# A change to a kernel

A Trainium2 kernel in raw Bass. Each change is traced through the code before it is run; then its result is given, and at the end why.

## The inputs

From the reference program:

~~~python
kernel_name = 'mk_gnn_preln_d4_gnn_r64_c1bc0d'
~~~

The reference program's inputs, by name, type and shape:

~~~text
x: float32 [100000, 128]
src: int32 [25000]
dst: int32 [25000]
edge_attr_128: float32 [25000, 128]
edge_type_9: int32 [25000]
L0_gnn_W_neigh1: float32 [128, 128]
L0_gnn_W_self1: float32 [128, 128]
L0_gnn_b_self1: float32 [128]
L0_gnn_W_neigh2: float32 [128, 128]
L0_gnn_W_self2: float32 [128, 128]
L0_gnn_b_self2: float32 [128]
L0_gnn_W_neigh3: float32 [128, 128]
L0_gnn_W_self3: float32 [128, 128]
L0_gnn_b_self3: float32 [128]
L1_gnn_W_O: float32 [128, 128]
L1_gnn_b_O: float32 [128]
L1_gnn_W_I: float32 [128, 128]
L1_gnn_b_I: float32 [128]
L1_gnn_W_S: float32 [128, 128]
L1_gnn_b_S: float32 [128]
L1_gnn_gamma: float32 [128]
L1_gnn_beta: float32 [128]
L2_gnn_W_msg: float32 [128, 128]
L2_gnn_b_msg: float32 [128]
L2_gnn_edge_embed: float32 [9, 128]
L2_gnn_W_ih: float32 [384, 128]
L2_gnn_W_hh: float32 [384, 128]
L2_gnn_b_ih: float32 [384]
L2_gnn_b_hh: float32 [384]
L3_gnn_W: float32 [128, 128]
L3_gnn_b: float32 [128]
~~~

## The kernel

This version passes the check below. Parts that the changes do not touch are left out, as marked.

~~~python
from contextlib import ExitStack
import concourse.bass as bass
from concourse import mybir
F32 = mybir.dt.float32
BF16 = mybir.dt.bfloat16
F16 = mybir.dt.float16
I32 = mybir.dt.int32
ALU = mybir.AluOpType
ACT = mybir.ActivationFunctionType
AX = mybir.AxisListType
D = 128
TILE = 4
ROWS = TILE * 128
EP = 125
# ... lines 15 to 17 left out
CHUNKS = 4
KEY_BITS = 11
KEY = 1 << KEY_BITS
def sweep(eng, first, n, last, body, unroll=4, back=3, ahead=3, special=1):
    together(eng, [(first, n, last, special, body)], unroll, back, ahead)
def together(eng, parts, unroll=4, back=3, ahead=3):
# ... lines 24 to 26 left out
        for first, n, last, _, body in parts:
# ... lines 28 to 38 left out
def slot_value(g, s, slots=4):
    return (g - s) * (16 // slots) + 16
class Net:
    def __init__(self, nc, ctx, N, E):
        self.nc, self.ctx, self.N, self.E = nc, ctx, N, E
    def sb(self, name, shape, dt=F32):
        return self.ctx.enter_context(self.nc.sbuf_tensor(name, shape, dt))
    def sem(self, name):
        return self.ctx.enter_context(self.nc.semaphore(name))
# ... lines 48 to 55 left out
    def sems(self, name, n):
        return [self.sem(f"{name}{k}") for k in range(n)]
# ... lines 58 to 73 left out
class Weights:
    def __init__(self, nc, m, a):
# ... lines 76 to 108 left out
        self.raw = early.enter_context(nc.sbuf_tensor("weights_raw", [128, len(mats), D], F32))
        self.bmsg = early.enter_context(nc.sbuf_tensor("bmsg_rows", [TYPES, D], F32))
        self.rest = [early.enter_context(nc.sbuf_tensor(f"embed_rest{k}", [TYPES, D], F32)) for k in range(3)]
# ... lines 112 to 120 left out
        for k, (_, ap, part) in enumerate(self.mats):
            act.dma_start(self.raw[:, k, :], ap[part * D:(part + 1) * D, :]).then_inc(self.s_in, 16)
        for k, (_, ap, part) in enumerate(self.cols):
# ... lines 124 to 128 left out
    def landed(self, eng):
        eng.wait_ge(self.s_in, 16 * (len(self.mats) + len(self.cols) + 4))
# ... lines 131 to 178 left out
class Phase:
    def __init__(self, m, name):
        self.m, self.name, self.stack, self.used, self.padded = m, name, ExitStack(), [], []
    def sb(self, name, shape, dt=F32):
        return self.stack.enter_context(self.m.nc.sbuf_tensor(f"{self.name}_{name}", shape, dt))
    def slots(self, name, shape, dt=F32, count=4):
        return [self.sb(f"{name}_{k}", shape, dt) for k in range(count)]
# ... lines 186 to 188 left out
    def sems(self, name, count=4):
        return [self.sem(f"{name}_{k}") for k in range(count)]
# ... lines 191 to 196 left out
class Flow:
    def __init__(self, eng, has, m=None):
        self.eng, self.has, self.m = eng, has, m
# ... lines 200 to 204 left out
    def after(self, sem, g):
        if self.has(g):
            self.wait(sem, g + 1)
    def landed(self, sems, g, v, per=16):
        if self.has(g):
            q = len(sems)
            self.wait(sems[v % q], (g - v % q) * (per // q) + per)
def edge_slots(P, *names):
    whole = [P.slots(name, [128, TILE, D]) for name in names]
    P.padded += [t[96:128] for w in whole for t in w]
    return [x for w in whole for x in (w, [t[0:EP] for t in w])]
def gathered(P, *names, width=D, count=4):
    whole = [P.slots(name, [128, TILE, width], count=count) for name in names]
    return [x for w in whole for x in (w, [t[0:EP] for t in w])]
# ... lines 219 to 224 left out
def edge_rows(table, i):
    return table[bass.ds(i * ROWS, ROWS), :].rearrange("(p c) f -> p c f", c=TILE)
# ... lines 227 to 229 left out
def finish(eng, sems, n, per=16):
    for v, sem in enumerate(sems):
        eng.wait_ge(sem, per * len(range(v, n, len(sems))))
class DenseFirst:
    def __init__(self, nc, m, a, P, first_group, n):
        N = m.N
        x_dram = a["x"]
        sb, groups = P.sb, -(-N // ROWS)
# ... lines 238 to 253 left out
        s_x, s_xr = P.sems("d1_x_in"), P.sems("d1_x_again")
# ... lines 255 to 257 left out
        s_h0, s_a1, s_a2, s_h, s_g = (P.sem("d1_" + k) for k in ("h0T", "a1T", "a2T", "hT", "g"))
# ... lines 259 to 420 left out
def beside(nc, m, a, P, chunk, sync=None, vector=None, gpsimd=None, tensor=None, sync_once=None, sync_end=None, vector_end=None,
           gpsimd_end=None):
    groups = -(-m.N // ROWS)
    first = chunk * groups // CHUNKS
# ... lines 425 to 430 left out
        def _(sp):
            if sync_once:
                sync_once(sp)
            sweeps(sp, dense.sync, sync, first_other=True)
            dense.stored(sp)
            if sync_end:
                sync_end(sp)
        @block.vector
        def _(dve):
            sweeps(dve, dense.vector, vector)
            if vector_end:
                vector_end(dve)
        @block.scalar
        def _(act):
            sweeps(act, dense.scalar, None)
        @block.gpsimd
        def _(pool):
            if gpsimd:
                gpsimd(pool)
            if gpsimd_end:
                gpsimd_end(pool)
        @block.tensor
        def _(pe):
            sweeps(pe, dense.tensor, tensor)
class EdgeLists:
    def __init__(self, nc, m):
        T, self.TC = m.E // EP, m.E // EP // 2
        self.nc, self.T, self.stack = nc, T, ExitStack()
        def sb(name, shape):
            return self.stack.enter_context(nc.sbuf_tensor("el_" + name, shape, I32))
        self.rows = [[sb(f"{k}{c}", [self.TC, EP]) for c in range(2)] for k in ("dst", "src", "typ", "prev")]
        self.key_rows, self.any_src = sb("key_rows", [128, EG]), sb("any_src", [EP, T])
        self.s_prev, self.s_src, self.s_ld, self.s_kl = (m.sem("el_" + k) for k in ("prev", "src", "rows", "key_rows"))
# ... lines 464 to 466 left out
        T, TC, r = self.T, self.TC, self.rows
# ... lines 468 to 476 left out
    def landed(self, eng, times=1):
        eng.wait_ge(self.s_ld, 16 * 9 * times)
        eng.wait_ge(self.s_kl, 16 * 2 * times)
def order_edges(nc, m, a, weights, lists):
    E = m.E
    T = E // EP
# ... lines 483 to 488 left out
    m.edge["ea"] = nc.dram_tensor("sorted_edge_attr", [E + 128 - EP, D], F32, kind="Internal").ap()
    m.ea_copied = 16 * (COPIES + 1)
    m.s_ea = m.nc.alloc_semaphore("edge_attr_copied")
    with Phase(m, "order") as P:
# ... lines 493 to 498 left out
            def _(sp):
                sp.dma_start(d[:], a["dst"].rearrange("(p t) -> p t", p=EP)).then_inc(s_d, 16)
                sp.dma_start(b[:], a["dst"][SPAN - 1:SPAN - 1 + (EP - 1) * SPAN].rearrange("(p t) -> p t", t=SPAN)[:, 0:2]).then_inc(s_d, 16)
                lists.sources(sp, a)
                sp.wait_ge(lists.s_prev, 1)
                lists.load(sp, a)
            @block.scalar
            def _(act):
                weights.load(act)
            @block.gpsimd
            def _(pool):
                nc.gpsimd.memset(lists.rows[3][0][0:1, :], -1).then_inc(lists.s_prev, 1)
                weights.constants(pool)
# ... lines 512 to 522 left out
            def _(pe):
                pe.wait_ge(weights.s_ms, 6)
                pe.wait_ge(s_v, 3)
                nc.tensor.matmul(m.bank[0][0:1, 0:1], total[:], m.ones[0:EP, 0:1], start=True, stop=False)
                nc.tensor.matmul(m.bank[0][0:1, 0:1], blate[:], m.ones[0:EP - 1, 0:1], start=False, stop=True).then_inc(s_t, 1)
# ... lines 528 to 537 left out
        s_l, s_r, s_k, s_p, s_q, s_a, s_e, s_o = (P.sem("r_" + k) for k in ("cols", "raw", "keys", "ones", "rank", "all", "ea", "out"))
# ... lines 539 to 611 left out
def edge_tables(nc, m):
    N, E = m.N, m.E
    T = E // EP
    TC = T // 2
    m.T, m.TC = T, TC
# ... lines 617 to 624 left out
    m.before = m.sb("before", [EP, TILE, EG])
# ... lines 626 to 628 left out
    m.i_dst = m.sb("i_dst", [128, T], I32)
# ... lines 630 to 633 left out
    m.VT = nc.dram_tensor("values", [T * 128, D], F32, kind="Internal").ap()
    m.XD = nc.dram_tensor("x_of_dst", [T * 128, D], F32, kind="Internal").ap()
# ... lines 636 to 643 left out
def edges_setup(nc, m, a, weights, lists):
    N, E = m.N, m.E
    T = E // EP
# ... lines 647 to 653 left out
    def sb(name, shape, dt=F32):
        return keep.enter_context(nc.sbuf_tensor("es_" + name, shape, dt))
# ... lines 656 to 668 left out
    ccorr, before = m.ccorr, m.before
# ... lines 670 to 697 left out
    with nc.Block() as block:
        @block.sync
        def _(sp):
            weights.embeddings(sp)
        @block.scalar
        def _(act):
            weights.keep(act)
            act.wait_ge(s_v, 8)
            for c in range(2):
                for k, table in ((0, m.KD), (1, m.KS), (2, m.KT)):
                    act.dma_start(table[c * TC:(c + 1) * TC, :], rf[k][c][:]).then_inc(s_st, 16)
            act.wait_ge(s_st, 16 * 6)
# ... lines 710 to 732 left out
        def _(dve):
            def count(i, u, has):
# ... lines 735 to 808 left out
            nc.vector.tensor_copy(m.i_dst[0:EP], cdst[:]).then_inc(s_v, 1)
# ... lines 810 to 819 left out
            nc.vector.tensor_scalar(dhi_i[:], m.i_dst[0:EP], 8, None, ALU.logical_shift_right).then_inc(s_v, 1)
            nc.vector.tensor_scalar(dlo_i[:], m.i_dst[0:EP], LOW - 1, None, ALU.bitwise_and).then_inc(s_v, 1)
# ... lines 822 to 830 left out
            groups = T // TILE
# ... lines 832 to 848 left out
        def _(pe):
            def count(i, u, has):
# ... lines 851 to 853 left out
                for c in range(TILE):
                    first = isinstance(i, int) and i == 0 and c == 0
# ... lines 856 to 887 left out
    with Phase(m, "positions") as P:
        s_ext, s_pg = P.sem("rows_125_126"), P.sems("stored")
        def store_positions(pool):
            def body(i, u, f):
                f.landed(s_pg, i - 4, u, 64)
                for c in range(TILE):
                    pool.indirect_dma_start(out=NODES.rearrange("n (k o) -> (n k) o", o=1), out_offset=index_of(i_position, i, c),
                                            in_=posf[:, i * TILE + c:i * TILE + c + 1], in_offset=None, bounds_check=2 * LOW * NH - 1, oob_is_err=False)\
                        .then_inc(s_pg[u], 16)
# ... lines 897 to 902 left out
        beside(nc, m, a, P, 0, gpsimd=store_positions, gpsimd_end=lambda pool: finish(pool, s_pg, n, 64), sync_once=fill,
               sync_end=lambda sp: sp.wait_ge(s_ext, 16 * 3))
    with Phase(m, "lookup") as P:
        s_lk, s_cp, s_f = P.sems("got"), P.sem("copied"), P.sem("table_rows")
        got = P.slots("row", [128, TILE, 2])
        def look_up(pool):
            def body(i, u, f):
                f.after(s_cp, i - 4)
                gather(pool, f, i_row, i, u, NODES, got, s_lk)
            every(pool, n, body)
        def copy(dve):
            def body(i, u, has):
                if has(i - 1):
                    v = (u - 1) % 4
                    f = Flow(dve, has)
                    f.landed(s_lk, i - 1, v, 64)
                    nc.vector.tensor_copy(tb[:, bass.ds((i - 1) * TILE, TILE)], got[v][0:EP, :, 1])
                    nc.vector.tensor_copy(m.inv_s[0:EP, bass.ds((i - 1) * TILE, TILE)], got[v][0:EP, :, 0]).then_inc(s_cp, 1)
# ... lines 921 to 933 left out
            nc.vector.scalar_tensor_tensor(m.i_src2[0:EP], csrc[:], 2.0, hi_f[:], ALU.mult, ALU.add).then_inc(s_f, 1)
        beside(nc, m, a, P, 1, vector=copy, vector_end=table_rows, gpsimd=look_up)
# ... lines 936 to 943 stand in the diff
def gather(pool, f, index, i, u, table, rows, landed):
    for c in range(TILE):
        pool.indirect_dma_start(out=rows[u][:, c, :], out_offset=None, in_=table, in_offset=index_of(index, i, c)).then_inc(landed[u], 16)
def scatter(pool, f, index, i, u, table, rows, landed):
    for c in range(TILE):
        pool.indirect_dma_start(out=table, out_offset=index_of(index, i, c), in_=rows[u][:, c, :], in_offset=None,
                                bounds_check=table.shape[0] - 1, oob_is_err=False).then_inc(landed[u], 16)
def value_tiles(m, i):
    return m.VT[bass.ds(i * ROWS, ROWS), :].rearrange("(p c) f -> p c f", c=TILE)
def turned(table, i):
    return table[bass.ds(i * 128, 128), :]
def first_last_sums(nc, m, V, i):
    for c in range(TILE):
        last = nc.tensor.matmul(m.bank[7][:, bass.ds((i * TILE + c) * 2, 2)], V[0:EP, c, :],
# ... lines 958 to 964 stand in the diff
        X = [[P.sb(f"rows{k}{c}", [TC, D]) for c in range(2)] for k in range(2)]
        R = [P.sb(f"shared{k}", [T // TILE, TILE * D]) for k in range(2)]
        s_hl, s_t, s_x, s_m, s_r, s_out = (P.sem(k) for k in ("hl", "turned", "rows", "summed", "shared", "out"))
        with nc.Block() as block:
            @block.vector
            def _(dve):
                nc.vector.tensor_copy(HL[:].rearrange("p k t -> p t k"), m.bank[7][:, 0:2 * T].rearrange("p (t k) -> p t k", k=2))\
                  .then_inc(s_hl, 1)
                for k in range(2):
                    for c in range(2):
                        dve.wait_ge(s_t, 2 * k + c + 1)
                        nc.vector.tensor_copy(X[k][c][:], m.bank[2 * k + c][0:TC, 0:D]).then_inc(s_x, 1)
# ... lines 977 to 980 left out
            def _(pe):
# ... lines 982 to 985 left out
                pe.wait_ge(s_x, 4)
# ... lines 987 to 994 left out
            def _(sp):
                table = m.VT.rearrange("(i p c) f -> p i (c f)", p=128, c=TILE)
                for k in range(2):
# ... lines 998 to 1003 stand in the diff
        self.st = P.slots(name + "_st", [128, tiles, 6])
        self.mv = P.slots(name + "_mv", [128, tiles, 2])
        self.sd = P.slots(name + "_sd", [128, tiles])
        self.rs = P.slots(name + "_rs", [128, tiles])
        self.nb = P.slots(name + "_nb", [128, tiles])
        self.s_st, self.s_mv, self.s_sd, self.s_rs, self.s_nb = (P.sem(f"{name}_{k}") for k in ("st", "mv", "sd", "rs", "nb"))
    def stats(self, dve, f, i, v, rows, np_=EP):
        nc = self.nc
        for j, r in enumerate(rows):
            last = nc.vector.bn_stats(self.st[v][0:np_, j, :], r)
        last.then_inc(self.s_st, 1)
        Flow(dve, f.has, self.m).after(self.s_st, i)
        for j in range(self.tiles):
            last = nc.vector.bn_aggr(self.mv[v][0:np_, j, :], self.st[v][0:np_, j, :])
        last.then_inc(self.s_mv, 1)
    def root(self, f, i, v, np_=EP):
        f.after(self.s_mv, i)
        self.nc.scalar.activation(self.sd[v][0:np_, :], self.mv[v][0:np_, :, 1], ACT.Sqrt, bias=self.m.col["eps"][0:np_, :])\
            .then_inc(self.s_sd, 1)
    def finish(self, f, i, v, np_=EP):
        nc = self.nc
        f.after(self.s_sd, i)
        nc.vector.reciprocal(self.rs[v][0:np_, :], self.sd[v][0:np_, :]).then_inc(self.s_rs, 1)
        f.after(self.s_rs, i)
        nc.vector.scalar_tensor_tensor(self.nb[v][0:np_, :], self.mv[v][0:np_, :, 0], -1.0, self.rs[v][0:np_, :], ALU.mult, ALU.mult)\
            .then_inc(self.s_nb, 1)
    def relu(self, out, rows, v, first=0, np_=EP):
        for j, r in enumerate(rows):
            k = first + j
# ... lines 1033 to 1039 stand in the diff
        hs_whole, hs = edge_slots(P, "h_src")
        hsT, a1T, a2T = P.slots("h_srcT", [128, EG]), P.slots("a1T", [128, EG]), P.slots("a2T", [128, EG])
        a1_whole, a1, a2_whole, a2 = edge_slots(P, "a1", "a2")
        ln = Norm(nc, m, P, TILE)
        krow, khits = P.slots("krow", [128, EG]), P.sb("khits", [EP, EG])
        within, total = (P.sb(k, [EP, m.T]) for k in ("within", "total"))
        s_kr, s_c, s_fin, s_ext = P.sems("krow"), P.sem("counts"), P.sem("finish"), P.sem("ext")
        s_g = P.sems("got")
        s_vo, s_1o, s_2o = (P.sems(k) for k in ("v_out", "a1_out", "a2_out"))
        s_h, s_T, s_hsT, s_hl = (P.sem(k) for k in ("h", "T", "hsT", "firstlast"))
        s_m1, s_a1T, s_m2, s_a2T, s_b1, s_a1, s_b2, s_a2 = (P.sem(k) for k in ("m1", "a1T", "m2", "a2T", "b1", "a1", "b2", "a2"))
        bS, b1, b2, r1, r2 = m.bank[0:2], m.bank[2], m.bank[3], m.bank[4], m.bank[5]
        P.s_pad = P.sem("pads")
        with nc.Block() as block:
            @block.gpsimd
            def _(pool):
                def body(i, u, f):
# ... lines 1057 to 1062 stand in the diff
                    if f.has(i - 4):
                        f.wait(s_c, (i - 3) * TILE)
                    kd = m.KD.rearrange("t p -> (t p)")[bass.ds(i * EG, EG)].rearrange("(a n) -> a n", a=1)
                    sp.dma_start(krow[u][:], kd.to_broadcast([128, EG])).then_inc(s_kr[u], 16)
                def body(i, u, has):
# ... lines 1068 to 1070 left out
                    if has(i - 4):
                        f.after(s_a1, i - 4)
                        sp.dma_start(edge_rows(m.TB1[m.T * 128:2 * m.T * 128, :], i - 4), a1_whole[u][:]).then_inc(s_1o[u], 16)
                    if has(i - 5):
                        v = (u - 5) % 4
                        f.after(s_a2, i - 5)
                        sp.dma_start(edge_rows(m.TB2[m.T * 128:2 * m.T * 128, :], i - 5), a2_whole[v][:]).then_inc(s_2o[v], 16)
# ... lines 1078 to 1082 left out
                for sems in (s_vo, s_1o, s_2o):
                    finish(sp, sems, n)
            @block.vector
            def _(dve):
                def body(i, u, has):
                    f = Flow(dve, has)
                    if has(i):
                        f.landed(s_g, i, u, 64)
                        ln.stats(dve, f, i, u, [xs[u][:, c, :] for c in range(TILE)])
# ... lines 1092 to 1118 left out
            def _(act):
                def body(i, u, has):
# ... lines 1121 to 1123 left out
                    if has(i - 1):
# ... lines 1125 to 1129 left out
                        ln.relu(hs[v], [xs[v][:, c, :] for c in range(TILE)], v).then_inc(s_h, 1)
# ... lines 1131 to 1149 left out
            def _(pe):
                def body(i, u, has):
# ... lines 1152 to 1160 left out
                    if has(i - 2):
                        v = (u - 2) % 4
                        f.after(s_h, i - 2)
# ... lines 1164 to 1173 left out
                    if has(i - 5):
                        f.after(s_a2T, i - 5)
                        f.after(s_a2, i - 6)
                        for c in range(TILE):
# ... lines 1178 to 1195 stand in the diff
        P.s_pad = P.sem("pads")
        bA, bM, bR, bK, bH = m.bank[0:2], m.bank[2:4], m.bank[4:6], m.bank[6], m.bank[7]
        with nc.Block() as block:
# ... lines 1199 to 1231 stand in the diff
                    if has(i - 4):
                        f.after(s_T, i - 4)
# ... lines 1234 to 1251 stand in the diff
                        f.after(s_m, i - 6)
                        nc.scalar.activation(hdT[v][:], bH[:, 0:EG], ACT.Copy).then_inc(s_hdT, 1)
                        f.after(s_agg, i - 2)
                        nc.scalar.activation(agg[v][:], bA[v % 2][:, 0:EG], ACT.Copy).then_inc(s_ac, 1)
                    if has(i - 3):
# ... lines 1257 to 1259 left out
                        f.landed(s_oo, i - 7, v)
                        nc.scalar.activation(o[v][:], bM[v % 2][:, 0:EG], ACT.Relu, bias=m.col["b1"]).then_inc(s_o, 1)
# ... lines 1262 to 1268 stand in the diff
                    f = Flow(pe, has)
                    key_row(nc, m, f, i, bK, s_row, s_sel, behind=1)
                    if has(i - 2):
                        v = (u - 2) % 4
                        f.after(s_h, i - 2)
                        f.after(s_hdT, i - 3)
                        for c in range(TILE):
                            last = nc.tensor.transpose(bH[:, c * EP:(c + 1) * EP], hd[v][:, c, :], m.ident[0:EP, 0:EP])
# ... lines 1277 to 1279 left out
                    if has(i - 4):
                        f.after(s_o, i - 4)
# ... lines 1282 to 1285 left out
                    if has(i - 3):
# ... lines 1287 to 1289 left out
                        f.after(s_o, i - 5)
# ... lines 1291 to 1332 left out
def layer(nc, m, k, H_in, H_out, table):
    n = m.T // TILE
    with Phase(m, f"B{k}") as P:
        V, S = P.slots("V", [128, TILE, D]), P.slots("S", [EP + 2, EG])
        h, agg, o = P.slots("h", [128, EG]), P.slots("agg", [128, EG]), P.slots("o", [128, EG])
        rows_whole, rows = edge_slots(P, "rows")
        s_V, s_h, s_oo, s_ro = (P.sems(x) for x in ("V", "h", "o_out", "rows_out"))
        s_row, s_sel, s_agg, s_ac, s_m, s_o, s_T, s_r = (P.sem(x) for x in ("keys", "sel", "agg", "aggcopy", "m", "o", "T", "r"))
        P.s_pad = P.sem("pads")
        with nc.Block() as block:
            @block.sync
            def _(sp):
                def load(f, i, u):
                    value_load(sp, m, f, i, u, V, s_V, s_agg)
                    f.after(s_m, i - 4)
                    sp.dma_start(h[u][:], turned(H_in, i)).then_inc(s_h[u], 16)
                def body(i, u, has):
                    f = Flow(sp, has)
                    if has(i + 3):
                        load(f, i + 3, (u + 3) % 4)
                    if has(i - 3):
                        v = (u - 3) % 4
                        f.after(s_r, i - 3)
                        sp.dma_start(edge_rows(table, i - 3), rows_whole[v][:]).then_inc(s_ro[v], 16)
# ... lines 1357 to 1373 left out
            def _(act):
                def body(i, u, has):
# ... lines 1376 to 1380 left out
                    if has(i - 1):
# ... lines 1382 to 1385 left out
                        nc.scalar.activation(o[v][:], m.bank[2 + v % 2][:, 0:EG], ACT.Relu, bias=m.col[f"b{k}"]).then_inc(s_o, 1)
# ... lines 1387 to 1414 left out
def take(nc, m, a, k, table, chunk):
    n = m.T // TILE
    with Phase(m, f"G{k}") as P:
        V_whole, V = gathered(P, "V")
        s_g, s_vo, s_hl = P.sems("got"), P.sems("v_out"), P.sem("firstlast")
        def gpsimd(pool):
            def body(i, u, f):
                f.landed(s_vo, i - 4, u)
                f.after(s_hl, i - 4)
                gather(pool, f, m.i_tb, i, u, table, V_whole, s_g)
            every(pool, n, body)
        def sync(sp):
            def body(i, u, has):
                if has(i - 1):
                    f = Flow(sp, has)
                    v = (u - 1) % 4
                    f.landed(s_g, i - 1, v, 64)
                    sp.dma_start(value_tiles(m, i - 1), V_whole[v][:]).then_inc(s_vo[v], 16)
            return 1, n, n, 0, body
        def tensor(pe):
            def body(i, u, has):
                if has(i - 1):
                    f = Flow(pe, has)
                    f.landed(s_g, i - 1, u - 1, 64)
                    first_last_sums(nc, m, V[(u - 1) % 4], i - 1).then_inc(s_hl, 1)
            return 1, n, n, 0, body
        beside(nc, m, a, P, chunk, sync=sync, gpsimd=gpsimd, tensor=tensor, sync_end=lambda sp: finish(sp, s_vo, n))
    share_segments(nc, m, f"G{k}_shared")
def third_layer(nc, m, a):
    n = m.T // TILE
    with Phase(m, "B3") as P:
        V, S = P.slots("V", [128, TILE, D]), P.slots("S", [EP + 2, EG])
        h, agg = P.slots("h", [128, EG]), P.slots("agg", [128, EG])
        x1_whole, x1, h1_whole, h1 = edge_slots(P, "x1", "h1")
        xd_whole, xd = gathered(P, "xd")
        ln = Norm(nc, m, P, TILE)
        s_V, s_h, s_x, s_ho, s_1o = (P.sems(x) for x in ("V", "h", "x", "h1_out", "x1_out"))
        s_row, s_sel, s_agg, s_ac, s_m, s_x1, s_h1 = (P.sem(x) for x in ("keys", "sel", "agg", "aggcopy", "m", "x1", "h1"))
        P.s_pad = P.sem("pads")
# ... lines 1454 to 1535 left out
def incoming(nc, m, a):
    n = m.T // TILE
    with Phase(m, "G3") as P:
        h = P.slots("h", [EP, TILE, D])
        x_whole, x, ea_whole, ea = gathered(P, "x", "ea")
        V_whole, V = edge_slots(P, "V")
        ln = Norm(nc, m, P, TILE)
        s_h, s_v, s_hl = (P.sem(k) for k in ("h", "v", "firstlast"))
        s_g, s_e, s_vo = (P.sems(k) for k in ("got", "ea", "v_out"))
        P.s_pad = P.sem("pads")
        with nc.Block() as block:
            @block.gpsimd
            def _(pool):
                def body(i, u, f):
                    f.after(s_h, i - 4)
                    gather(pool, f, m.i_src2, i, u, m.XE, x_whole, s_g)
                every(pool, n, body)
# ... lines 1553 to 1557 left out
                def body(i, u, has):
                    f = Flow(sp, has)
                    if has(i + 3):
                        load(f, i + 3, (u + 3) % 4)
                    if has(i - 3):
                        v = (u - 3) % 4
                        f.after(s_v, i - 3)
                        sp.dma_start(value_tiles(m, i - 3), V_whole[v][:]).then_inc(s_vo[v], 16)
# ... lines 1566 to 1599 left out
            def _(pe):
                def body(i, u, has):
                    f = Flow(pe, has)
                    f.after(s_v, i)
                    first_last_sums(nc, m, V[u], i).then_inc(s_hl, 1)
                sweep(pe, 0, n, n - 1, body, back=4, ahead=0, special=0)
    share_segments(nc, m, "G3_shared")
def outgoing_self(nc, m, P):
    n = m.T // TILE
    V, S = P.slots("V", [128, TILE, D]), P.slots("S", [EP + 2, EG])
# ... lines 1610 to 1613 left out
    s_V, s_h, s_x, s_sc = (P.sems(x) for x in ("V", "h", "x1", "xg_out"))
    s_row, s_sel, s_agg, s_ac, s_T, s_hT, s_m, s_g = (P.sem(x) for x in ("keys", "sel", "agg", "aggcopy", "T", "hT", "m", "g"))
    P.s_pad = P.sem("pads")
# ... lines 1617 to 1627 left out
        sweep(sp, 0, n, n, body, back=5, ahead=0, special=0)
    def gpsimd(pool):
        def body(i, u, f):
            f.after(s_g, i)
            f.landed(s_x, i, u)
            f.landed(s_sc, i - 4, u, 64)
            scatter(pool, f, m.i_dstf, i, u, m.XG, xg_whole, s_sc)
        every(pool, n, body)
        finish(pool, s_sc, n, 64)
# ... lines 1637 to 1662 left out
        sweep(act, 0, n, n, body, back=5, ahead=0, special=0)
# ... lines 1664 to 1716 left out
    for k, landed in enumerate((s_early, s_late)):
# ... lines 1718 to 1727 left out
def add_incoming(nc, m, P, load, table, weight):
# ... lines 1729 to 1737 left out
    first, kept = P.slots("first", [EP, TILE]), P.slots("kept", [EP, TILE], BF16)
    later = P.slots("later", [EP, TILE])
    s_l, s_e, s_k = (P.sems(x) for x in ("r", "ea", "k"))
    s_v, s_eq, s_m, s_sT, s_w, s_o, s_i = (P.sem(x) for x in ("val", "eq", "m", "sumT", "w", "o", "idx"))
# ... lines 1742 to 1745 left out
    P.s_pad = P.sem("pads")
    def sync(sp):
        def body(i, u, has):
            f = Flow(sp, has)
            f.after(s_v, i - 4)
            sp.dma_start(r_whole[u][:], edge_rows(load, i)).then_inc(s_l[u], 16)
            sp.dma_start(ea_whole[u][:], attr_rows(m, i)).then_inc(s_e[u], 16)
            Flow(sp, has, m).after(s_eq, i - 4)
            window_load(sp, m, i, u, krow, s_k)
        sweep(sp, 0, n, n - 1, body, back=4, ahead=0, special=0)
    def vector(dve):
# ... lines 1757 to 1765 left out
        def body(i, u, has):
# ... lines 1767 to 1798 left out
            if has(i + 1):
                v = (u + 1) % 4
                f.after(s_seen, i + 1)
                nc.vector.tensor_scalar(first[v][:], seen[v][:], 0.5, None, ALU.is_lt).then_inc(s_first, 1)
# ... lines 1803 to 1807 left out
    def tensor(pe):
        def count(f, i, u, k):
# ... lines 1810 to 1850 left out
    def scalar(act):
        def body(i, u, has):
# ... lines 1853 to 1857 left out
            if has(i - 1):
# ... lines 1859 to 1864 left out
                nc.scalar.activation(out[v][:], m.bank[2 + v % 2][0:EP, :].rearrange("p (c f) -> p c f", c=TILE), ACT.Copy)\
                  .then_inc(s_o, 1)
        pads_clear(P, act)
        act.wait_ge(s_pad, 1)
        sweep(act, 0, n, n, body, back=5, ahead=0, special=0)
    def gpsimd(pool):
        def body(i, u, f):
            f.after(s_o, i)
            f.after(s_i, i)
            scatter_blocks(pool, f, i, u, rows_of_src, table, out_whole, s_early, s_late)
        every(pool, n, body)
        blocks_landed(Flow(pool, lambda g: True), n - 1, s_early, s_late)
# ... lines 1877 to 1883 left out
            def _(sp):
                own[0](sp)
                sums[0](sp)
            @block.vector
            def _(dve):
                own[1](dve)
                sums[1](dve)
            @block.scalar
            def _(act):
                own[2](act)
                sums[2](act)
            @block.gpsimd
            def _(pool):
                own[3](pool)
                sums[3](pool)
            @block.tensor
            def _(pe):
                own[4](pe)
                sums[4](pe)
def batch_norm(nc, m, a):
    N = m.N
    n = -(-N // ROWS)
    with Phase(m, "BN") as P:
        g, st = P.slots("g", [128, TILE, D], count=8), P.sb("stats", [128, n * 6])
        mv, c = P.sb("mv", [128, 2]), P.sb("c", [128, 8])
        s_in, s_T, s_s, s_v, s_a, s_r = P.sems("g_in", 8), P.sem("turned"), P.sem("stats"), P.sem("chain"), P.sem("sqrt"), P.sem("rows")
        rest = N - (n - 1) * ROWS
        def rows_of(i):
            count = rest if isinstance(i, int) and i == n - 1 else ROWS
            return m.XG[bass.ds(i * ROWS, count), D:2 * D].rearrange("(p j) f -> p j f", j=TILE), count // TILE
        with nc.Block() as block:
            @block.sync
            def _(sp):
                def body(i, u, has):
                    f = Flow(sp, has)
                    f.after(s_T, i - 8)
                    rows, q = rows_of(i)
                    sp.dma_start(g[u][0:q], rows).then_inc(s_in[u], 16)
                sweep(sp, 0, n, n - 1, body, unroll=8, back=8, ahead=0, special=1)
            @block.tensor
            def _(pe):
                def body(i, u, has):
                    f = Flow(pe, has)
                    f.landed(s_in, i, u)
                    f.after(s_s, i - 4)
                    q = rows_of(i)[1]
                    for j in range(TILE):
                        last = nc.tensor.transpose(m.bank[u % 4][:, j * q:(j + 1) * q], g[u][0:q, j, :], m.ident[0:q, 0:q])
                    last.then_inc(s_T, 1)
# ... lines 1933 to 1939 left out
            def _(dve):
                def body(i, u, has):
                    f = Flow(dve, has)
                    f.after(s_T, i)
                    nc.vector.bn_stats(st[:, bass.ds(i * 6, 6)], m.bank[u % 4][:, 0:TILE * rows_of(i)[1]]).then_inc(s_s, 1)
                sweep(dve, 0, n, n - 1, body, unroll=8, back=4, ahead=0, special=1)
# ... lines 1946 to 1961 left out
                nc.vector.tensor_copy(m.Brow[:], m.bank[4][:, D:2 * D]).then_inc(s_v, 1)
            @block.scalar
# ... lines 1964 to 1970 stand in the diff
        h_whole, h = gathered(P, "h")
        V_whole, V = edge_slots(P, "V")
        hT, trow, one = P.slots("hT", [128, EG]), P.slots("types", [3 * TYPES, EG]), P.slots("onehot", [3 * TYPES, EG], BF16)
        s_i, s_T, s_hT, s_m, s_one, s_v, s_hl = (P.sem(k) for k in ("idx", "T", "hT", "m", "onehot", "v", "firstlast"))
        s_g, s_ty, s_vo = (P.sems(k) for k in ("got", "types", "v_out"))
        P.s_pad = P.sem("pads")
        with nc.Block() as block:
            @block.gpsimd
            def _(pool):
                def body(i, u, f):
                    f.after(s_T, i - 4)
# ... lines 1982 to 1987 stand in the diff
                    f = Flow(sp, has)
                    f.after(s_one, i - 4)
                    keys = m.KT.rearrange("t p -> (t p)")[bass.ds(i * EG, EG)].rearrange("(a n) -> a n", a=1)
                    sp.dma_start(trow[u][:], keys.to_broadcast([3 * TYPES, EG])).then_inc(s_ty[u], 16)
                sweep(sp, 0, n, n - 1, body, back=4, ahead=0, special=0)
                finish(sp, s_vo, n)
            @block.vector
            def _(dve):
                def body(i, u, has):
                    f = Flow(dve, has)
                    f.landed(s_ty, i, u)
                    f.after(s_m, i - 4)
                    nc.vector.tensor_scalar(one[u][:], trow[u][:], m.type_id[:], None, ALU.is_equal).then_inc(s_one, 1)
                clear_pads(nc, P, dve)
                sweep(dve, 0, n, n - 1, body, back=4, ahead=0, special=0)
# ... lines 2003 to 2025 left out
            def _(pe):
                def body(i, u, has):
                    f = Flow(pe, has)
                    if has(i):
                        f.landed(s_g, i, u, 64)
# ... lines 2031 to 2045 left out
                    if has(i - 2):
                        v = (u - 2) % 4
# ... lines 2048 to 2066 stand in the diff
        bA = m.bank[6:8]
        V, krow, S = (P.slots("V", [128, TILE, D]), P.slots("krow", [128, EG]), P.slots("S", [EP + 2, EG]))
        agg = P.slots("agg", [128, EG])
        s_V, s_k = P.sems("V"), P.sems("k")
        s_sel, s_agg, s_ac = (P.sem(k) for k in ("sel", "agg", "aggcopy"))
        P.s_pad = P.sem("pads")
        with nc.Block() as block:
            @block.sync
            def _(sp):
                def body(i, u, has):
# ... lines 2077 to 2079 left out
                    if has(i - 5):
                        v = (u - 5) % 4
                        f.after(s["fin"], i - 5)
                        sp.dma_start(edge_rows(m.XD, i - 5), out_whole[v][:]).then_inc(s_o[v], 16)
                sweep(sp, -4, n, n + 4, body, unroll=8, back=5, ahead=4, special=0)
                finish(sp, s_o, n)
            @block.gpsimd
# ... lines 2087 to 2098 stand in the diff
                finish(pool, s_sc, n, 64)
            @block.vector
            def _(dve):
                def body(i, u, has):
                    f = Flow(dve, has)
                    if has(i - 5):
                        v = (u - 5) % 4
                        f.after(s["back"], i - 5)
                        f.landed(s_o, i - 9, v)
                        f.landed(s_sc, i - 9, v, 64)
                        nc.vector.tensor_tensor(out[v][:], bB[0:np_, :].rearrange("p (c f) -> p c f", c=TILE), x[(u - 5) % 8][:, :, 0:D], ALU.add)\
# ... lines 2110 to 2136 left out
            def _(act):
# ... lines 2138 to 2162 left out
                sweep(act, 0, n, n + 4, body, unroll=8, back=9, ahead=0, special=0)
            @block.tensor
            def _(pe):
                def body(i, u, has):
# ... lines 2167 to 2173 stand in the diff
                        last.then_inc(s["T"], 1)
                    if has(i - 1):
# ... lines 2176 to 2185 left out
                    if has(i - 4):
# ... lines 2187 to 2189 left out
                        for c in range(TILE):
                            last = nc.tensor.transpose(bB[0:np_, c * D:(c + 1) * D], hn[v % 2][:, c * span:(c + 1) * span], m.ident[:])
# ... lines 2192 to 2195 left out
                sweep(pe, -1, n, n + 3, body, unroll=8, back=5, ahead=1, special=0)
def gru_dense(nc, m, a):
    N = m.N
    n = -(-N // ROWS)
    with Phase(m, "P3") as P:
# ... lines 2201 to 2210 left out
        s_x, s_o, s_xh, s_b = P.sems("x_in"), P.sems("out"), P.sems("xh_out", 8), P.sem("shift")
# ... lines 2212 to 2217 left out
        with nc.Block() as block:
            @block.sync
            def _(sp):
                def body(i, u, has):
                    f = Flow(sp, has)
                    if has(i + 3):
# ... lines 2224 to 2226 left out
                        sp.dma_start(x[v][:], m.XG[bass.ds(base_of(i + 3), ROWS), :].rearrange("(p j) f -> p j f", j=TILE)).then_inc(s_x[v], 16)
# ... lines 2228 to 2233 left out
                    if has(i - 7):
# ... lines 2235 to 2237 left out
                        sp.dma_start(m.out[bass.ds(base_of(i - 7) + lo * TILE, ROWS - lo * TILE), :].rearrange("(p j) f -> p j f", j=TILE),
                                     out[v][lo:128]).then_inc(s_o[v], 16)
# ... lines 2240 to 2379 left out
def leaving(nc, m, a):
    n = m.T // TILE
    with Phase(m, "O") as P:
        x_whole, x = gathered(P, "x")
# ... lines 2384 to 2387 left out
        ln = Norm(nc, m, P, TILE)
        s_h, s_T, s_hT, s_l, s_L = (P.sem(k) for k in ("h", "T", "hT", "l", "L"))
        s_eq, s_m, s_o = (P.sem(k) for k in ("eq", "m", "o"))
        s_x, s_k = P.sems("x"), P.sems("k")
        s_early, s_late = P.sem("early_landed"), P.sem("late_landed")
        P.s_pad = P.sem("pads")
        bT, bL, bS = m.bank[0:2], m.bank[2:4], m.bank[4:6]
        with nc.Block() as block:
            @block.sync
            def _(sp):
                def body(i, u, has):
                    f = Flow(sp, has)
                    if has(i + 3):
                        w = (u + 3) % 4
                        f.after(s_h, i - 1)
                        sp.dma_start(x_whole[w][:], edge_rows(m.XD, i + 3)).then_inc(s_x[w], 16)
# ... lines 2404 to 2427 left out
            def _(act):
                def body(i, u, has):
# ... lines 2430 to 2432 left out
                    if has(i - 1):
# ... lines 2434 to 2436 left out
                        ln.relu(h[v], [x[v][:, c, :] for c in range(TILE)], v).then_inc(s_h, 1)
# ... lines 2438 to 2442 left out
                    if has(i - 7):
# ... lines 2444 to 2446 left out
                        nc.scalar.activation(out[v][:], bS[v % 2][0:EP, :].rearrange("p (c f) -> p c f", c=TILE), ACT.Copy).then_inc(s_o, 1)
# ... lines 2448 to 2485 left out
            def _(pool):
                def body(i, u, f):
                    f.after(s_o, i)
                    scatter_blocks(pool, f, i, u, m.i_srcf, m.out, out_whole, s_early, s_late)
                every(pool, n, body)
                blocks_landed(Flow(pool, lambda g: True), n - 1, s_early, s_late)
def network(nc, m, a):
    with ExitStack() as ctx:
        m.ctx = ctx
        m.bank = [ctx.enter_context(nc.psum_tensor(f"bank{k}", [128, 512], F32)) for k in range(8)]
# ... lines 2496 to 2499 left out
        m.X2H = nc.dram_tensor("x2_and_h", [m.N, 2 * D], F32, kind="Internal").ap()
        edge_tables(nc, m)
# ... lines 2502 to 2509 stand in the diff
        third_layer(nc, m, a)
        incoming(nc, m, a)
# ... lines 2512 to 2519 stand in the diff
    import concourse.bacc as _bacc
    from concourse import mybir as _mybir
# ... lines 2522 to 2527 left out
    N, E = arrays["x"].shape[0], arrays["src"].shape[0]
# ... lines 2529 to 2533 left out
~~~

## The check

Each version is built for the chip and then run in the instruction-level simulator with its race detector on. The run must end, and the outputs must be finite and agree with the reference within bounds. A version can fail by a data race, a semaphore race, a deadlock, NaN or inf, wrong values, a read of memory that it has not written, or a refusal by the build. The simulator fills memory that was never written with NaN and refuses most reads of bytes that still belong to an earlier tile.

## Change 1, to the kernel above

~~~diff
--- before.py
+++ after.py
@@ -936,8 +936,18 @@
     keep.close()
     lists.stack.close()
     weights.early.close()
-def every(pool, n, body):
-    for i in range(n):
+class RowsAhead:
+    def __init__(self, nc, m, name, index, table, width, count):
+        self.stack = ExitStack()
+        self.index, self.table, self.count, self.fetched = index, table, count, 0
+        self.whole = [self.stack.enter_context(nc.sbuf_tensor(f"{name}_{k}", [128, TILE, width], F32)) for k in range(count)]
+        self.landed = m.sems(name + "_landed", count)
+    def fetch(self, pool, groups):
+        for g in range(self.fetched, self.fetched + groups):
+            gather(pool, None, self.index, g, g % self.count, self.table, self.whole, self.landed)
+        self.fetched += groups
+def every(pool, n, body, first=0):
+    for i in range(first, n):
         body(i, i % 4, Flow(pool, lambda g: 0 <= g < n))
 def index_of(index, i, c):
     return bass.IndirectOffsetOnAxis(ap=index[:, i * TILE + c:i * TILE + c + 1], axis=0)
@@ -958,7 +968,7 @@
                                 m.ind[0:EP, bass.ds(i * TILE + c, 1), :].rearrange("p a k -> p (a k)"),
                                 start=True, stop=True, skip_group_check=True)
     return last
-def share_segments(nc, m, name):
+def share_segments(nc, m, name, gpsimd=None):
     TC, T = m.TC, m.T
     with Phase(m, name) as P:
         HL = P.sb("first_last", [128, 2, T])
@@ -998,6 +1008,10 @@
                     sp.wait_ge(s_r, k + 1)
                     sp.dma_start(table[EP + k], R[k][:]).then_inc(s_out, 16)
                 sp.wait_ge(s_out, 32)
+            @block.gpsimd
+            def _(pool):
+                if gpsimd:
+                    gpsimd(pool)
 class Norm:
     def __init__(self, nc, m, P, tiles, name="ln"):
         self.nc, self.m, self.tiles = nc, m, tiles
@@ -1033,7 +1047,7 @@
             last = self.nc.scalar.activation(out[0:np_, j, :], r, ACT.Relu, scale=self.rs[v][0:np_, k:k + 1],
                                              bias=self.nb[v][0:np_, k:k + 1])
         return last
-def edges_start(nc, m, a):
+def edges_start(nc, m, a, targets):
     n, E = m.T // TILE, m.E
     with Phase(m, "A") as P:
         xs_whole, xs = gathered(P, "x_src")
@@ -1057,6 +1071,7 @@
                     f.after(s_h, i - 4)
                     gather(pool, f, m.i_src, i, u, a["x"], xs_whole, s_g)
                 every(pool, n, body)
+                targets.fetch(pool, 4)
             @block.sync
             def _(sp):
                 def load(f, i, u):
@@ -1178,18 +1193,18 @@
                             last = nc.tensor.transpose(r2[0:EP, c * D:(c + 1) * D], a2T[(u - 5) % 4][:, c * EP:(c + 1) * EP], m.ident[:])
                         last.then_inc(s_b2, 1)
                 sweep(pe, 0, n, n + 4, body, back=6, ahead=0, special=0)
-    share_segments(nc, m, "A_shared")
-def first_layer(nc, m, a):
+    share_segments(nc, m, "A_shared", gpsimd=lambda pool: targets.fetch(pool, 2))
+def first_layer(nc, m, a, targets):
     n = m.T // TILE
     table = m.TB1[0:m.T * 128, :]
     with Phase(m, "B1") as P:
-        xd_whole, xd = gathered(P, "x_dst")
+        xd_whole, xd = targets.whole, [t[0:EP] for t in targets.whole]
         hd, hdT = P.slots("h_dst", [EP, TILE, D]), P.slots("h_dstT", [128, EG])
         ln = Norm(nc, m, P, TILE)
         V, S = P.slots("V", [128, TILE, D]), P.slots("S", [EP + 2, EG])
         agg, o = P.slots("agg", [128, EG]), P.slots("o", [128, EG])
         rows_whole, rows = edge_slots(P, "rows")
-        s_g, s_xo = P.sems("got"), P.sems("x_out")
+        s_g, s_xo = targets.landed, P.sems("x_out")
         s_h, s_hT, s_hdT = P.sem("h"), P.sem("hT"), P.sem("hdT")
         s_V, s_oo, s_ro = (P.sems(x) for x in ("V", "o_out", "rows_out"))
         s_row, s_sel, s_agg, s_ac, s_m, s_o, s_T, s_r = (P.sem(x) for x in ("keys", "sel", "agg", "aggcopy", "m", "o", "T", "r"))
@@ -1199,33 +1214,33 @@
             @block.gpsimd
             def _(pool):
                 def body(i, u, f):
-                    f.after(s_h, i - 4)
-                    f.landed(s_xo, i - 4, u)
-                    gather(pool, f, m.i_dst, i, u, a["x"], xd_whole, s_g)
-                every(pool, n, body)
+                    f.after(s_h, i - 8)
+                    f.landed(s_xo, i - 8, u)
+                    gather(pool, f, m.i_dst, i, i % 8, a["x"], xd_whole, s_g)
+                every(pool, n, body, first=targets.fetched)
             @block.sync
             def _(sp):
-                def body(i, u, has):
-                    f = Flow(sp, has)
+                def body(i, w, has):
+                    f, u = Flow(sp, has), w % 4
                     if has(i):
-                        f.landed(s_g, i, u, 64)
-                        sp.dma_start(edge_rows(m.XD, i), xd_whole[u][:]).then_inc(s_xo[u], 16)
+                        f.landed(s_g, i, w, 64)
+                        sp.dma_start(edge_rows(m.XD, i), xd_whole[w][:]).then_inc(s_xo[u], 16)
                     if has(i + 1):
                         value_load(sp, m, f, i + 1, (u + 1) % 4, V, s_V, s_agg)
                     if has(i - 4):
                         f.after(s_r, i - 4)
                         sp.dma_start(edge_rows(table, i - 4), rows_whole[u][:]).then_inc(s_ro[u], 16)
-                sweep(sp, -1, n, n + 3, body, back=5, ahead=1, special=0)
+                sweep(sp, -1, n, n + 3, body, unroll=8, back=5, ahead=1, special=0)
                 finish(sp, s_xo, n)
                 finish(sp, s_oo, n)
                 finish(sp, s_ro, n)
             @block.vector
             def _(dve):
-                def body(i, u, has):
-                    f = Flow(dve, has)
+                def body(i, w, has):
+                    f, u = Flow(dve, has), w % 4
                     if has(i):
-                        f.landed(s_g, i, u, 64)
-                        ln.stats(dve, f, i, u, [xd[u][:, c, :] for c in range(TILE)])
+                        f.landed(s_g, i, w, 64)
+                        ln.stats(dve, f, i, u, [xd[w][:, c, :] for c in range(TILE)])
                     if has(i - 1):
                         ln.finish(f, i - 1, (u - 1) % 4)
                         row_selectors(nc, m, f, i - 1, (u - 1) % 4, bK, S, s_row, s_sel, s_agg)
@@ -1234,18 +1249,18 @@
                         f.landed(s_ro, i - 8, u)
                         nc.vector.tensor_copy(rows[u][:], bR[u % 2][0:EP, :].rearrange("p (c f) -> p c f", c=TILE)).then_inc(s_r, 1)
                 clear_pads(nc, P, dve)
-                sweep(dve, 0, n, n + 3, body, back=8, ahead=0, special=0)
+                sweep(dve, 0, n, n + 3, body, unroll=8, back=8, ahead=0, special=0)
             @block.scalar
             def _(act):
-                def body(i, u, has):
-                    f = Flow(act, has)
+                def body(i, w, has):
+                    f, u = Flow(act, has), w % 4
                     if has(i):
                         ln.root(f, i, u)
                     if has(i - 1):
                         v = (u - 1) % 4
                         f.after(ln.s_nb, i - 1)
                         f.after(s_hT, i - 5)
-                        ln.relu(hd[v], [xd[v][:, c, :] for c in range(TILE)], v).then_inc(s_h, 1)
+                        ln.relu(hd[v], [xd[(w - 1) % 8][:, c, :] for c in range(TILE)], v).then_inc(s_h, 1)
                     if has(i - 2):
                         v = (u - 2) % 4
                         f.after(s_hT, i - 2)
@@ -1262,7 +1277,7 @@
                     if has(i - 4):
                         Flow(act, has, m).after(s_o, i - 4)
                         act.dma_start(turned(m.HDb, i - 4), o[u][:]).then_inc(s_oo[u], 16)
-                sweep(act, 0, n, n + 3, body, back=8, ahead=0, special=0)
+                sweep(act, 0, n, n + 3, body, unroll=8, back=8, ahead=0, special=0)
             @block.tensor
             def _(pe):
                 def body(i, u, has):
@@ -1964,7 +1979,7 @@
             def _(act):
                 act.wait_ge(s_v, 1)
                 nc.scalar.activation(c[:, 0:1], mv[:, 1:2], ACT.Sqrt, bias=m.col["eps"]).then_inc(s_a, 1)
-def messages(nc, m, a):
+def messages(nc, m, a, targets):
     n = m.T // TILE
     with Phase(m, "G4") as P:
         rows_of_src = P.sb("rows_of_src", [128, m.T], I32)
@@ -1982,6 +1997,7 @@
                     gather(pool, f, rows_of_src, i, u, m.X2H.rearrange("n (k f) -> (n k) f", k=2), h_whole, s_g)
                 pool.wait_ge(s_i, 1)
                 every(pool, n, body)
+                targets.fetch(pool, 2)
             @block.sync
             def _(sp):
                 def body(i, u, has):
@@ -2048,19 +2064,18 @@
                         f.after(s_v, i - 2)
                         first_last_sums(nc, m, V[v], i - 2).then_inc(s_hl, 1)
                 sweep(pe, 0, n, n + 1, body, back=4, ahead=0, special=0)
-    share_segments(nc, m, "G4_shared")
-def gru(nc, m, a):
+    share_segments(nc, m, "G4_shared", gpsimd=lambda pool: targets.fetch(pool, 2))
+def gru(nc, m, a, targets):
     np_, W, span = EP, EG, EP
     n = m.T // TILE
     with Phase(m, "B5") as P:
-        x_whole = P.slots("x", [128, TILE, 2 * D], count=8)
-        x = [t[0:np_] for t in x_whole]
+        x = [t[0:np_] for t in targets.whole]
         out_whole = P.slots("out", [128, TILE, D])
         out = [o[0:np_] for o in out_whole]
         P.padded += [t[96:128] for t in out_whole]
         hT, z, nT = (P.slots(k, [128, W]) for k in ("hT", "z", "n"))
         r, rn, dT, q, hn, hnm = (P.slots(k, [128, W], count=2) for k in ("r", "rn", "d", "q", "hnew", "rnm"))
-        s_x, s_o, s_sc = P.sems("x_in"), P.sems("out"), P.sems("scattered")
+        s_o, s_sc = P.sems("out"), P.sems("scattered")
         names = ("T", "hT", "r_sum", "z_sum", "gates", "r", "z", "rn", "t2", "n", "d", "q", "hnew", "back", "fin")
         s = {k: P.sem(k) for k in names}
         bT, bB, bR, bZ, bN, bI = m.bank[0:6]
@@ -2087,12 +2102,10 @@
             def _(pool):
                 f = Flow(pool, lambda g: 0 <= g < n)
                 for i in range(-2, n + 6):
-                    if f.has(i + 2):
+                    if f.has(i + 2) and i + 2 >= targets.fetched:
                         w = (i + 2) % 8
-                        k = w % 4
                         f.after(s["fin"], i - 6)
-                        f.after(s["T"], i - 2)
-                        gather(pool, f, m.i_dst, i + 2, k, m.X2H, x_whole[w - k:w - k + 4], s_x)
+                        gather(pool, f, m.i_dst, i + 2, w, m.X2H, targets.whole, targets.landed)
                     if f.has(i - 6):
                         f.after(s["fin"], i - 6)
                         scatter(pool, f, m.i_dstf, i - 6, (i - 6) % 4, m.out, out_whole, s_sc)
@@ -2167,7 +2180,7 @@
                     f = Flow(pe, has)
                     if has(i):
                         w = u % 8
-                        f.landed(s_x, i, u % 4, 64)
+                        f.landed(targets.landed, i, w, 64)
                         f.after(s["hT"], i - 1)
                         for c in range(TILE):
                             last = nc.tensor.transpose(bT[:, c * span:(c + 1) * span], x[w][:, c, D:2 * D], m.ident[0:span, 0:span])
@@ -2502,8 +2515,10 @@
         weights, lists = Weights(nc, m, a), EdgeLists(nc, m)
         order_edges(nc, m, a, weights, lists)
         edges_setup(nc, m, a, weights, lists)
-        edges_start(nc, m, a)
-        first_layer(nc, m, a)
+        targets = RowsAhead(nc, m, "x_of_targets", m.i_dst, a["x"], D, 8)
+        edges_start(nc, m, a, targets)
+        first_layer(nc, m, a, targets)
+        targets.stack.close()
         take(nc, m, a, 1, m.TB1, 2)
         layer(nc, m, 2, m.HDb, m.HDa, m.TB2[0:m.T * 128, :])
         take(nc, m, a, 2, m.TB2, 3)
@@ -2512,8 +2527,10 @@
         self_and_incoming(nc, m, a)
         batch_norm(nc, m, a)
         gru_dense(nc, m, a)
-        messages(nc, m, a)
-        gru(nc, m, a)
+        targets = RowsAhead(nc, m, "x2_and_h_of_targets", m.i_dst, m.X2H, 2 * D, 8)
+        messages(nc, m, a, targets)
+        gru(nc, m, a, targets)
+        targets.stack.close()
         leaving(nc, m, a)
 def kernel(**inputs):
     import numpy as _np
~~~

### Trace

1. Hunks in order.
 - `RowsAhead`: `count` tensors `[128, TILE, width]`, one `landed` semaphore each, `fetch` gathering the next groups. `every` gains `first`.
 - `share_segments` gains a gpsimd body.
 - `edges_start`: `targets.fetch(pool, 4)` after its own gathers; the shared step fetches 2.
 - `first_layer`: `xd` becomes 8 slots, `s_g` 8 semaphores, `s_xo` stays `P.sems("x_out")`; pool waits move from `i - 4` to `i - 8`; the sync, vector and scalar loops use `unroll=8`, `w` for x slots and `u = w % 4` otherwise.
 - `messages`: fetches 2, then 2 in the shared step.
 - `gru`: `x` and its landing semaphores come from `targets`; the wait on `s["T"]` goes.
 - `network`: builds and closes both `targets`.

2. Are the gathers legal and sourced? `gather(pool, None, ...)` never uses `f`. The index columns come from `m.i_dst`, `[128, T]`, whose rows 0 to 124 are written in `edges_setup` by `tensor_copy(m.i_dst[0:EP], cdst[:])`; the writer of the last three rows is not printed, though the old gathers read the same columns. `a["x"]` is an input. `m.X2H` is produced in phases before `messages`; `targets` for it is created after `gru_dense`. Pool DMAs are the indirect kind, which the Trainium skill's DMA page gives to GPSIMD. Nothing bad here.

3. Space: 8 × 4 × 128 × 4 = 16 KiB per partition for x, and 32 KiB for X2H, now live during `edges_start` and `messages` as well. The total cannot be formed, since several allocations are left out. Within `first_layer` the growth is 8 KiB; in `gru` it is nil.

4. Landing counts of the 8-slot buffers. `landed` with q = 8, per = 64 waits for `(g - v % 8) * 8 + 64`. Group 0: 64; group 5 on slot 5: 64; group 8 on slot 0: 128; group 13 on slot 5: 128. Each gather adds 4 × 16 = 64 to `landed[g % 8]`. The counts agree. `fetched` is 4 after the first block and 6 after the shared step, so `every(..., first=6)` starts at group 6. The slots of groups 6 and 7 are fresh and group 8 is the first reuse.

5. Does a gather overwrite x while it is read? Gather 8 goes into slot 0. Its readers are DVE `stats` of group 0, ACT `relu` of group 0 and the SP store of group 0. `f.after(s_h, 0)` waits for one ACT increment, which follows `s_nb`, which follows the statistics: the compute reads are covered. The store must be covered by `f.landed(s_xo, i - 8, u)`, taken next.

6. The store semaphore. `P.sems("x_out")` uses the default `count=4`, so there are four. SP executes `f.landed(s_g, i, w, 64)` and `sp.dma_start(edge_rows(m.XD, i), xd_whole[w][:]).then_inc(s_xo[u], 16)` with `u = w % 4`. Thus groups 0, 4, 8, 12 all increment `s_xo[0]`. Pool at i = 8, u = 0 waits for `(0 - 0) * (16 // 4) + 16 = 16`; at i = 12 it waits for `(4 - 0) * 4 + 16 = 32`; at i = 13, u = 1, group 5: `(5 - 1) * 4 + 16 = 32`. These numbers are right if the stores on one semaphore finish one after another.

7. Is store 0 complete before store 4 starts? In the old code gather 4 waited for `landed(s_xo, 0)`, so store 4, which needs gather 4, followed store 0's completion. Now gather 4 is not behind any store: groups 0 to 5 were gathered before the phase, and `landed[4]` can already be 64. SP's path from store 0 to store 4 is: trips 0 to 3 issue stores 0 to 3 and `value_load` for groups 1 to 4. Those loads are passed `s_agg`, a compute semaphore. Trip 4 stores x before its `f.after(s_r, 0)`. No printed wait on this path names `s_xo`; the body of `value_load` is left out, but it receives only `V, s_V, s_agg` besides the flow.

8. Could the compute chain imply store 0's completion? Aggregation uses V and selectors; `s_h` and `s_hT` come from reads of x in SBUF. Nothing there depends on the write of `m.XD` landing. SP's `finish(sp, s_xo, n)` comes only at the end. So stores 0 and 4 can be in flight together, both incrementing `s_xo[0]`.

9. Does the same SP queue order them? The Trainium skill's DMA page says completion is not FIFO per issuing engine, and that two DMAs in flight on one semaphore let a wait pass on the later DMA's early engine completions. So `s_xo[0] >= 16` can be met with some of store 4's sixteen and only part of store 0's. Gather 8 could then write slot 0 while store 0 still reads it.

10. A middle trip: gather 20 waits for group 12's store, value `(12 - 0) * 4 + 16 = 64`. Store 16 needs gather 16, which waited for store 8 (value 48), not for store 12. The final `finish` waits for the total and is harmless. The first faulty wait needs n above 8; with 25000 edges, `EP = 125` and `TILE = 4`, n is 50.

11. `gru`: was the dropped `f.after(s["T"], i - 2)` needed? Formerly group i + 2 shared a semaphore with group i − 2, so that wait kept one gather outstanding per semaphore. Now each slot has its own. Group 8 (i = 6) waits for `fin` of group 0, and `fin` follows PE's `f.landed(targets.landed, i, w, 64)`. That closes the semaphore count, and also slot reuse, since the `fin` add is the late printed reader of `x`. Fetched is 4, and the first in-phase gather is group 4 at i = 2, in a fresh slot. This hunk gave the semaphores the treatment that `s_xo` lacks.

12. Other indices in `first_layer`: ACT reads `xd[(w - 1) % 8]`, group 8 at trip 9 with w = 1, slot 0, correct. Four-slot buffers keep `u = w % 4`; since 8 is a multiple of 4, slots agree with the unchanged PE loop. `s_ro` and `s_oo` keep four buffers beside four semaphores.

13. Weighing: the x store keeps four semaphores for eight slots, and the pool's wait at group 8 can be met by different increments. A possible data race on slot 0 is its consequence. The remaining risk to the forecast is a detector that treats SP's stores as ordered, which the DMA rules do not support. The expected first failure is a semaphore race on `x_out`.

Verdict before the run: it fails with a semaphore race (chance of passing: 12 in 100).

### Result

The version failed with a semaphore race.

~~~text
SemaphoreRace: SP (I-9682) increments semaphore 140:B1_x_out_0 from 16 to 32 and is not ordered after Pool (I-9080)'s wait for it >= 16, which can be met by SP (I-9669) (incremented it to 16) and also by this update: on hardware the wait may pass after either.
~~~

## Trying a fix

Steps 6 to 9 found this fault: SP's stores of groups 0 and 4 both raise `B1_x_out_0`, to 16 and to 32, while Pool's wait for 16 at group 8 can be met by either. The repair gives each of the eight x slots its own store semaphore.

~~~diff
--- before.py
+++ after.py
@@ -1205,5 +1205,5 @@
         agg, o = P.slots("agg", [128, EG]), P.slots("o", [128, EG])
         rows_whole, rows = edge_slots(P, "rows")
-        s_g, s_xo = targets.landed, P.sems("x_out")
+        s_g, s_xo = targets.landed, P.sems("x_out", 8)
         s_h, s_hT, s_hdT = P.sem("h"), P.sem("hT"), P.sem("hdT")
         s_V, s_oo, s_ro = (P.sems(x) for x in ("V", "o_out", "rows_out"))
@@ -1216,5 +1216,5 @@
                 def body(i, u, f):
                     f.after(s_h, i - 8)
-                    f.landed(s_xo, i - 8, u)
+                    f.landed(s_xo, i - 8, i % 8)
                     gather(pool, f, m.i_dst, i, i % 8, a["x"], xd_whole, s_g)
                 every(pool, n, body, first=targets.fetched)
@@ -1225,5 +1225,5 @@
                     if has(i):
                         f.landed(s_g, i, w, 64)
-                        sp.dma_start(edge_rows(m.XD, i), xd_whole[w][:]).then_inc(s_xo[u], 16)
+                        sp.dma_start(edge_rows(m.XD, i), xd_whole[w][:]).then_inc(s_xo[w], 16)
                     if has(i + 1):
                         value_load(sp, m, f, i + 1, (u + 1) % 4, V, s_V, s_agg)
~~~

With eight semaphores, store 8 follows gather 8, which waits for store 0 at 16; gather 16 waits for `(8 - 0) * 2 + 16 = 32`. Each wait therefore has one meeting store, and `finish` adapts to the list length. The patch adds four semaphores, whose total against the 256 on the core, of which some are reserved, cannot be counted from the printed lines. A fault hidden behind this one, in `gru` or the shared steps, is the other risk; both weigh little. Chance of passing: 86 in 100.

The patched version passed the check.

The pass confirms that eight store semaphores, raised and awaited by slot, end the race; the patched version was not run on a chip. It cures the fault: store 8 waits for gather 8, and that for store 0. It gives up no overlap and no part of the change, only four more semaphores. The forecast's risks, the semaphore total and a hidden second fault, did not come about. No other printed ring calls for the same mend.

## Why change 1 failed

The rule comes from the message and from the Trainium skill's DMA page: with two DMAs in flight on one semaphore, a wait can pass on the later one's early engine completions. In the passing kernel gather 4 waited for store 0 through `f.landed(s_xo, i - 4, u)`, and store 4 waited for gather 4. On a chip gather 8 could overwrite slot 0 while store 0 reads it; not run.

The trace in hindsight. Steps 6 to 9 decided it: four semaphores for eight slots, and no printed wait between stores 0 and 4. The message bears out the semaphore and the engines.

Step 7 rested on the body of `value_load`, left out, judged by its arguments; the message bears it out. An increment ordered after the one that a `>=` wait counts is safe, so this race would not have been reported if SP had waited for store 0 before store 4. Step 3 left the space total open; the patched version, with the same buffers, was built and passed. Step 2's unprinted writer of the last rows of `m.i_dst` caused no failure in that pass. Step 10's finding that n exceeds 8 is borne out by a Pool wait on this semaphore, which needs group 8. Step 11's clearing of `gru` agrees with the pass.

To carry over. When a DMA buffer ring grows from four to eight slots and early fetches remove the wait that spaced its stores, check that each store is still ordered after the earlier store's increment on its semaphore, or after the wait that counts it. Where it is not, restore such a wait or let the store semaphores grow with the ring, with the increment and the wait both indexed by the new slot.
